# A change to a kernel

A Trainium2 kernel in raw Bass. Each change is traced through the code before it is run; then its result is given, and at the end why.

## The inputs

From the reference program:

~~~python
kernel_name = 'mk_gnn_resnorm_d1_gnn_r64_162c45'
_drawn_inputs = setup_inputs
def setup_inputs(seed: int=0):
    np.random.seed(seed)
    _w = jnp.asarray
    def _rec_inputs():
        import jax
        import jax.numpy as jnp
        _gk = jax.random.key(seed)
        x = -0.0003713 + 1 * jax.random.normal(jax.random.fold_in(_gk, 1), (100000, 128), jnp.float32)
        src = jax.random.randint(jax.random.fold_in(_gk, 2), (50000,), 0, 100000, jnp.int32)
        dst = jax.random.randint(jax.random.fold_in(_gk, 3), (50000,), 0, 100000, jnp.int32)
        _o = jnp.argsort(dst, stable=True)
        src = src[_o]
        dst = dst[_o]
        edge_weight = jax.random.uniform(jax.random.fold_in(_gk, 12), (50000,), jnp.float32, 0.0, 1)
        return (x, src, dst, edge_weight)
    x, src, dst, edge_weight = _rec_inputs()
    def _L0_gnn_setup():
        import jax, jax.numpy as jnp
        import numpy as np
        N = 100000
        E = 12500
        D = 128
        key = jax.random.key(seed)
        ks = jax.random.split(key, 12)
        s = lambda fan_in: 1.0 / np.sqrt(fan_in)
        return {'h': jax.random.normal(ks[0], (N, D), dtype=jnp.float32), 'w': jax.random.uniform(ks[1], (E,), dtype=jnp.float32), 'src': jax.random.randint(ks[2], (E,), 0, N, dtype=jnp.int32), 'dst': jax.random.randint(ks[3], (E,), 0, N, dtype=jnp.int32), 'W1': jax.random.uniform(ks[4], (2 * D + 1, D), jnp.float32, -s(2 * D + 1), s(2 * D + 1)), 'b1': jnp.zeros((D,), jnp.float32), 'W2': jax.random.uniform(ks[5], (D, D), jnp.float32, -s(D), s(D)), 'b2': jnp.zeros((D,), jnp.float32), 'U1': jax.random.uniform(ks[6], (2 * D, D), jnp.float32, -s(2 * D), s(2 * D)), 'c1': jnp.zeros((D,), jnp.float32), 'U2': jax.random.uniform(ks[7], (D, D), jnp.float32, -s(D), s(D)), 'c2': jnp.zeros((D,), jnp.float32)}
    _L0_gnn_all = _L0_gnn_setup()
    _L0_gnn_in = {k: v for k, v in _L0_gnn_all.items() if k in ('W1', 'b1', 'W2', 'b2', 'U1', 'c1', 'U2', 'c2')}
    del _L0_gnn_all
    return {'x': x, 'src': src, 'dst': dst, 'edge_weight': edge_weight, 'L0_gnn_W1': _L0_gnn_in['W1'], 'L0_gnn_b1': _L0_gnn_in['b1'], 'L0_gnn_W2': _L0_gnn_in['W2'], 'L0_gnn_b2': _L0_gnn_in['b2'], 'L0_gnn_U1': _L0_gnn_in['U1'], 'L0_gnn_c1': _L0_gnn_in['c1'], 'L0_gnn_U2': _L0_gnn_in['U2'], 'L0_gnn_c2': _L0_gnn_in['c2']}
def setup_inputs(seed=0):
    import zlib
    import numpy as np
    out = dict(_drawn_inputs(seed))
    spreads = {'L0_gnn_b1': (0.0, 2.0),
     'L0_gnn_b2': (0.0, 0.725),
     'L0_gnn_c1': (0.0, 0.1),
     'L0_gnn_c2': (0.0, 0.1)}
    factors = {'edge_weight': 48.452, 'L0_gnn_W1': 2.964}
    for name, (base, spread) in spreads.items():
        noise = np.random.default_rng([zlib.crc32(name.encode()), seed]).standard_normal(out[name].shape)
        drawn = base * np.exp(spread * noise) if base else spread * noise
        out[name] = jnp.asarray(drawn.astype(out[name].dtype))
    for name, factor in factors.items():
        out[name] = (out[name] * factor).astype(out[name].dtype)
    return out
~~~

## The kernel

This version passes the check below.

~~~python
import numpy as np
import concourse.bass as bass
from concourse import mybir
from contextlib import ExitStack
P = 128
def build(nc, x, src, dst, edge_weight, W1, b1, W2, b2, U1, c1, U2, c2, out):
    f32, bf16, i32 = mybir.dt.float32, mybir.dt.bfloat16, mybir.dt.int32
    ALU, ACT = mybir.AluOpType, mybir.ActivationFunctionType
    ds = bass.ds
    N, D = x.shape
    E = src.shape[0]
    assert D == P
    EB = 512
    G = EB // P
    STEPS = -(-E // EB)
    NB = 2 * EB
    assert -(-N // NB) == STEPS
    RING = 4
    LONG = 8
    LAG = LONG - 1
    AHEAD = 1
    LEFT = STEPS % LONG
    ROUNDS = STEPS // LONG
    PE_ROUNDS = STEPS // RING
    assert LONG == 2 * RING and 1 <= LEFT < RING
    CH = -(-E // (P * P))
    EP = CH * P * P
    FULL = E // P
    REST = E - FULL * P
    CF = FULL // P
    RF = FULL - CF * P
    SKIP = 1 << 20
    NEG = -3.0e38
    EPS = 1e-5
    with ExitStack() as ctx:
        def sb(name, shape, dt=f32):
            return ctx.enter_context(nc.sbuf_tensor(name, shape, dt))
        def sem(name):
            return ctx.enter_context(nc.semaphore(name))
        mask_d = nc.dram_tensor("mask_d", (EP + 1,), bf16).ap()
        wpart_d = nc.dram_tensor("wpart_d", (CH * P, 3, 3, P), bf16).ap()
        part_d = nc.dram_tensor("part_d", (3, 2, D), bf16).ap()
        src_d, dst_d = (nc.dram_tensor(n, (E, 1), i32).ap() for n in ("src_d", "dst_d"))
        w_d = nc.dram_tensor("w_d", (E, 1), i32).ap()
        last_d = nc.dram_tensor("last_d", (STEPS, P, G * D), f32).ap()
        w1a, w1b, w2 = sb("w1a", [P, D]), sb("w1b", [P, D]), sb("w2", [P, D])
        u1a, u1b, u2 = sb("u1a", [P, D]), sb("u1b", [P, D]), sb("u2", [P, D])
        b1c, b2c, c1c, c1e, eps = (sb(n, [P, 1]) for n in ("b1c", "b2c", "c1c", "c1e", "eps"))
        eps2 = sb("eps2", [P, 1])
        mask0 = sb("mask0", [1, 1], bf16)
        ident = sb("ident", [P, P])
        row2 = sb("row2", [1, 2, D])
        part2 = sb("part2", [1, 3, 2, D], bf16)
        wc9 = sb("wc9", [P, D], bf16)
        c23 = sb("c23", [P, G * D], bf16)
        ones = sb("ones", [P, P], bf16)
        ints = sb("ints", [P, 3, CH, P], i32)
        wrow = sb("wrow", [P, CH, P])
        srcf, dstf, lastf, nowf, latef = (sb(n, [P, CH * P]) for n in ("srcf", "dstf", "lastf", "nowf", "latef"))
        limit = sb("limit", [P, CH * P], i32)
        flagp = sb("flagp", [P, 2])
        ones1 = sb("ones1", [P, 1])
        flags = sb("flags", [1, 2], i32)
        maskr = sb("maskr", [P, CH, P], bf16)
        wp = sb("wp", [P, CH, 3, P], bf16)
        src_t, dst_t, now_t, late_t = (sb(n, [P, CH * P], i32) for n in ("src_t", "dst_t", "now_t", "late_t"))
        CW = E // 16
        assert CW * 16 == E
        chunk = sb("chunk", [P, CW], i32)
        chunk_pos = sb("chunk_pos", [P, CW])
        before = sb("before", [P, CW])
        place = sb("place", [P, CH * P])
        place_i = sb("place_i", [P, CH * P], i32)
        count = sb("count", [P, CH * P])
        rank = sb("rank", [P, CH * P])
        moved = sb("moved", [P, 4], i32)
        gi = sb("gi", [P, RING, 2, G], i32)
        si = sb("si", [P, LONG, G], i32)
        li = sb("li", [P, RING, G], i32)
        xs = sb("xs", [P, RING, G, D])
        xd = sb("xd", [P, RING, G, D])
        mk = sb("mk", [P, RING, EB], bf16)
        w9 = sb("w9", [P, RING, EB], bf16)
        xn = sb("xn", [P, RING, 2 * G, D])
        on = sb("on", [P, RING, 2 * G, D])
        oe = sb("oe", [P, LONG, G, D])
        rs = sb("rs", [P, RING, G, D])
        xsT, xdT, h1, h2 = (sb(n, [P, EB]) for n in ("xsT", "xdT", "h1", "h2"))
        agg = sb("agg", [P, 2, EB])
        xnT = sb("xnT", [P, 2, EB])
        hn = sb("hn", [P, 2, EB])
        stats = sb("stats", [P, 3, G, 6])
        mv = sb("mv", [P, 3, G, 2])
        std = sb("std", [P, 3, G])
        rstd = sb("rstd", [P, 3, G])
        def bank(name):
            return ctx.enter_context(nc.psum_tensor(name, [P, EB], f32))
        pXs = bank("pXs")
        pXdH = bank("pXdH")
        pMU = bank("pMU")
        pZe = bank("pZe")
        pXn = bank("pXn")
        pHn = bank("pHn")
        pZn = [bank("pZn0"), bank("pZn1")]
        padded = sem("padded")
        consts_ok = sem("consts_ok")
        zeroed = sem("zeroed")
        ident_ok = sem("ident_ok")
        weights_in = sem("weights_in")
        rows_in = sem("rows_in")
        dst_in = sem("dst_in")
        edges_in = sem("edges_in")
        chain = sem("chain")
        sort_chain = sem("sort_chain")
        indices_ok = sem("indices_ok")
        scratch_ok = sem("scratch_ok")
        parts_ok = sem("parts_ok")
        parts_out = sem("parts_out")
        parts_in = sem("parts_in")
        scratch_out = sem("scratch_out")
        tables_T = sem("tables_T")
        b2u_done = sem("b2u_done")
        tables_ok = sem("tables_ok")
        c1e_ok = sem("c1e_ok")
        xn_in = [sem(f"xn_in{k}") for k in range(RING)]
        aux_in = [sem(f"aux_in{k}") for k in range(RING)]
        gathered = [sem(f"gathered{k}") for k in range(RING)]
        on_out = [sem(f"on_out{k}") for k in range(RING)]
        oe_out = [sem(f"oe_out{k}") for k in range(LONG)]
        gi_ok = sem("gi_ok")
        si_ok = sem("si_ok")
        li_ok = sem("li_ok")
        e_xT = sem("e_xT")
        e_h1 = sem("e_h1")
        e_msg = sem("e_msg")
        e_h2 = sem("e_h2")
        e_z = sem("e_z")
        n_xT = sem("n_xT")
        n_h = sem("n_h")
        n_z = sem("n_z")
        xsT_ok, xdT_ok = sem("xsT_ok"), sem("xdT_ok")
        h1_ok, h2_ok = sem("h1_ok"), sem("h2_ok")
        xnT_ok, hn_ok = sem("xnT_ok"), sem("hn_ok")
        agg_ok = sem("agg_ok")
        added = sem("added")
        stat_ok = sem("stat_ok")
        var_ok = sem("var_ok")
        std_ok = sem("std_ok")
        rstd_ok = sem("rstd_ok")
        norm_ok = sem("norm_ok")
        scattered = [sem(f"scattered{k}") for k in range(LONG)]
        rs_in = [sem(f"rs_in{k}") for k in range(RING)]
        late_out = [sem(f"late_out{k}") for k in range(RING)]
        iota_ok = sem("iota_ok")
        flag_in = sem("flag_in")
        flag_sum = sem("flag_sum")
        flag_ok = sem("flag_ok")
        chunk_free = sem("chunk_free")
        chunk_in = sem("chunk_in")
        compared = sem("compared")
        counted = sem("counted")
        moved_free = sem("moved_free")
        moved_ok = sem("moved_ok")
        moved_out = sem("moved_out")
        sorted_in = sem("sorted_in")
        NW = 10
        block = ctx.enter_context(nc.Block())
        @block.sync
        def _(sp):
            cr = "(c r l) -> r c l"
            def load_list(t, a, n, done):
                sp.dma_start(t[:, 0:CF, :], a[0:CF * P * P].rearrange(cr, r=P, l=P)).then_inc(done, 16)
                sp.dma_start(t[0:RF, CF, :], a[CF * P * P:FULL * P].rearrange("(r l) -> r l", l=P)).then_inc(done, 16)
                sp.dma_start(t[RF:RF + 1, CF, 0:n - FULL * P], a[FULL * P:n].rearrange("(r l) -> r l", r=1)
                             ).then_inc(done, 16)
            def load_edges(src, dst, weight, dst_done, done):
                load_list(ints[:, 1], dst, E, dst_done)
                load_list(ints[:, 2], dst[1:E], E - 1, dst_done)
                load_list(ints[:, 0], src, E, done)
                load_list(wrow[:, :, :].bitcast(i32), weight, E, done)
            sp.wait_ge(padded, 1)
            load_edges(src, dst, edge_weight.bitcast(i32), dst_in, edges_in)
            sp.dma_start(row2[0:1, 0, :], W1[2 * D:2 * D + 1, :]).then_inc(rows_in, 16)
            sp.dma_start(row2[0:1, 1, :], c2.rearrange("(a d) -> a d", a=1)).then_inc(rows_in, 16)
            for t, a in ((w1a, W1[0:D, :]), (w1b, W1[D:2 * D, :]), (u1a, U1[0:D, :]), (w2, W2[:, :]),
                         (u2, U2[:, :]), (u1b, U1[D:2 * D, :])):
                sp.dma_start(t[:, :], a).then_inc(weights_in, 16)
            for t, a in ((b1c, b1), (b2c, b2), (c1c, c1), (c1e, c1)):
                sp.dma_start(t[:, :], a.rearrange("(d a) -> d a", a=1)).then_inc(weights_in, 16)
            sp.wait_ge(flag_ok, 1)
            unsorted = sp.value_load(flags[0:1, 0:1])
            with sp.If(unsorted > 0):
                with sp.Fori(0, E // CW) as c:
                    sp.wait_ge(chunk_free, c + 1)
                    sp.dma_start(chunk[:, :], dst[ds(c * CW, CW)].rearrange("(a e) -> a e", a=1)
                                 .broadcast_to([P, CW])).then_inc(chunk_in, 16)
                sp.wait_ge(moved_out, 16 * 3 * CH * P)
                load_edges(*(t.rearrange("e a -> (e a)") for t in (src_d, dst_d, w_d)), sorted_in, sorted_in)
            def node_load(i, u):
                k, step, turn = u % RING, LONG * i + u, 2 * i + u // RING
                first = step * NB
                if isinstance(i, int):
                    first = min(first, N - NB)
                if not isinstance(i, int) or turn > 0:
                    sp.wait_ge(added, 3 * (step - RING) + 2)
                sp.dma_start(xn[:, k], x[ds(first, NB), :].rearrange("(p g) d -> p g d", p=P)
                             ).then_inc(xn_in[k], 16)
            def aux_load(i, u):
                k, step, turn = u % RING, LONG * i + u, 2 * i + u // RING
                if not isinstance(i, int) or turn > 0:
                    sp.wait_ge(agg_ok, step - RING + 1)
                sp.dma_start(mk[:, k], mask_d[ds(step * EB, EB)].rearrange("(a e) -> a e", a=1)
                             .broadcast_to([P, EB])).then_inc(aux_in[k], 16)
                sp.dma_start(w9[0:9, k].rearrange("q (t l) -> q t l", l=P),
                             wpart_d[ds(step * G, G)].rearrange("t c a l -> (c a) t l")).then_inc(aux_in[k], 16)
            def stores(i, u):
                k, step = u % RING, LONG * i + u
                sp.wait_ge(norm_ok, 3 * step + 2)
                p0 = (step * NB - (N - NB)) // (2 * G) if isinstance(i, int) and (step + 1) * NB > N else 0
                sp.dma_start(out[ds(step * NB, NB - p0 * 2 * G), :].rearrange("(p g) d -> p g d", g=2 * G),
                             on[p0:P, k]).then_inc(on_out[k], 16)
                with sp.If(late > 0):
                    sp.wait_ge(norm_ok, 3 * step + 3)
                    sp.dma_start(last_d[ds(step, 1)].rearrange("a p f -> (a p) f"),
                                 oe[:, u].rearrange("p g d -> p (g d)")).then_inc(oe_out[u], 16)
                with sp.Else():
                    sp.sem_inc(oe_out[u], 16)
            assert (STEPS * NB - N) % (2 * G) == 0
            node_load(0, 0)
            node_load(0, 1)
            sp.wait_ge(zeroed, 1)
            sp.wait_ge(parts_ok, 1)
            sp.dma_start(part_d.rearrange("(o c) k d -> o (c k d)", o=1),
                         part2[0:1].rearrange("p c k d -> p (c k d)")).then_inc(parts_out, 16)
            sp.wait_ge(parts_out, 16)
            for c in range(3):
                sp.dma_start(wc9[3 * c:3 * c + 3, :],
                             part_d[c, 0:1, :].broadcast_to([3, D])).then_inc(parts_in, 16)
            sp.dma_start(c23[0:3, :].rearrange("c (g d) -> c g d", g=G),
                         part_d[:, 1:2, :].broadcast_to([3, G, D])).then_inc(parts_in, 16)
            sp.wait_ge(scratch_out, 16 * 5)
            aux_load(0, 0)
            aux_load(0, 1)
            sp.wait_ge(flag_ok, 2)
            late = sp.value_load(flags[0:1, 1:2])
            def step_of(i, u):
                j, v = i + (u + 2) // LONG, (u + 2) % LONG
                if not isinstance(i, int) or LONG * j + v < STEPS:
                    node_load(j, v)
                    aux_load(j, v)
                stores(i, u)
            for u in range(LONG):
                step_of(0, u)
            with sp.Fori(1, ROUNDS - 1) as i:
                for u in range(LONG):
                    step_of(i, u)
            for u in range(LONG):
                step_of(ROUNDS - 1, u)
            for u in range(LEFT):
                step_of(ROUNDS, u)
            for j in range(LONG):
                sp.wait_ge(oe_out[j], 16 * (ROUNDS + (j < LEFT)))
                sp.wait_ge(scattered[j], 16 * G * (ROUNDS + (j < LEFT)))
            def row_load(i, u):
                if not isinstance(i, int) or i > 0:
                    sp.wait_ge(late_out[u], 16 * G * i)
                sp.dma_start(rs[:, u].rearrange("p g d -> p (g d)"),
                             last_d[ds(RING * i + u, 1)].rearrange("a p f -> (a p) f")).then_inc(rs_in[u], 16)
            with sp.If(late > 0):
                for u in range(RING):
                    row_load(0, u)
                with sp.Fori(1, STEPS // RING) as i:
                    for u in range(RING):
                        row_load(i, u)
                for u in range(STEPS % RING):
                    row_load(STEPS // RING, u)
                for j in range(RING):
                    sp.wait_ge(late_out[j], 16 * G * (STEPS // RING + (j < STEPS % RING)))
        @block.gpsimd
        def _(pool):
            pool.memset(ident[:, :], 0.0).then_inc(ident_ok, 1)
            pool.memset(wc9[:, :], 0.0)
            pool.memset(c23[:, :], 0.0)
            pool.memset(w9[:, :, :], 0.0).then_inc(zeroed, 1)
            pool.wait_ge(ident_ok, 1)
            pool.affine_select(out=ident[:, :], in_=ident[:, :], compare_op=ALU.not_equal, fill=1.0, base=0,
                               pattern=[[-1, P]], channel_multiplier=1).then_inc(ident_ok, 1)
            for c in range(CH):
                last = pool.iota(limit[:, c * P:(c + 1) * P], pattern=[[0, P]],
                          base=(c * P + 1) * (NB // G) + AHEAD * NB, channel_multiplier=NB // G)
            last.then_inc(iota_ok, 1)
            pool.wait_ge(flag_ok, 1)
            unsorted = pool.value_load(flags[0:1, 0:1])
            with pool.If(unsorted > 0):
                for c in range(CH):
                    pool.iota(place_i[:, c * P:(c + 1) * P], pattern=[[1, P]], base=c * P * P,
                              channel_multiplier=P)
                pool.iota(chunk[:, :], pattern=[[1, CW]], base=0, channel_multiplier=0).then_inc(iota_ok, 1)
                pool.sem_inc(moved_free, 1)
                with pool.Fori(0, CH * P) as c:
                    pool.wait_ge(moved_ok, c + 1)
                    pool.nop(nofuse=True)
                    for k, t in ((1, src_d), (2, dst_d), (3, w_d)):
                        pool.indirect_dma_start(t[:, :], bass.IndirectOffsetOnAxis(ap=moved[:, 0:1], axis=0),
                                                moved[:, k:k + 1], None, bounds_check=E - 1, oob_is_err=False
                                                ).then_inc(moved_out, 16)
                    pool.wait_ge(moved_out, (c + 1) * 48)
                    pool.nop(nofuse=True)
                    pool.sem_inc(moved_free, 1)
            def gathers(i, u):
                k, step, turn = u % RING, LONG * i + u, 2 * i + u // RING
                reused = not isinstance(i, int) or turn > 0
                pool.wait_ge(gi_ok, step + 1)
                if reused:
                    pool.wait_ge(e_xT, step - RING + 1)
                pool.nop(nofuse=True)
                for j in range(G):
                    pool.indirect_dma_start(xs[:, k, j, :], None, x[:, :],
                                            bass.IndirectOffsetOnAxis(ap=gi[:, k, 0, j:j + 1], axis=0)
                                            ).then_inc(gathered[k], 16)
                if reused:
                    pool.wait_ge(added, 3 * (step - RING) + 3)
                    pool.nop(nofuse=True)
                for j in range(G):
                    pool.indirect_dma_start(xd[:, k, j, :], None, x[:, :],
                                            bass.IndirectOffsetOnAxis(ap=gi[:, k, 1, j:j + 1], axis=0)
                                            ).then_inc(gathered[k], 16)
            def scatters(i, u):
                step = LONG * i + u
                pool.wait_ge(si_ok, step + 1)
                pool.wait_ge(norm_ok, 3 * step + 3)
                if not isinstance(i, int) or step + AHEAD < STEPS:
                    pool.wait_ge(on_out[(u + AHEAD) % RING], 16 * (2 * i + (u + AHEAD) // RING + 1))
                pool.nop(nofuse=True)
                for j in range(G):
                    pool.indirect_dma_start(out[:, :], bass.IndirectOffsetOnAxis(ap=si[:, u, j:j + 1], axis=0),
                                            oe[:, u, j, :], None, bounds_check=N - 1, oob_is_err=False
                                            ).then_inc(scattered[u], 16)
            for u in range(LAG):
                gathers(0, u)
            for j in range(AHEAD):
                pool.wait_ge(on_out[j], 16)
            gathers(0, LAG)
            scatters(0, 0)
            with pool.Fori(1, ROUNDS) as i:
                for u in range(LONG):
                    gathers(i, u)
                    scatters(i - (u < LAG), (u - LAG) % LONG)
            for u in range(LEFT):
                gathers(ROUNDS, u)
                scatters(ROUNDS - 1, (u - LAG) % LONG)
            for step in range(STEPS - LAG, STEPS):
                scatters(step // LONG, step % LONG)
            for j in range(LONG):
                pool.wait_ge(scattered[j], 16 * G * (ROUNDS + (j < LEFT)))
            def late_scatters(i, u):
                pool.wait_ge(li_ok, RING * i + u + 1)
                pool.wait_ge(rs_in[u], 16 * (i + 1))
                pool.nop(nofuse=True)
                for j in range(G):
                    pool.indirect_dma_start(out[:, :], bass.IndirectOffsetOnAxis(ap=li[:, u, j:j + 1], axis=0),
                                            rs[:, u, j, :], None, bounds_check=N - 1, oob_is_err=False
                                            ).then_inc(late_out[u], 16)
            pool.wait_ge(flag_ok, 2)
            late = pool.value_load(flags[0:1, 1:2])
            with pool.If(late > 0):
                with pool.Fori(0, STEPS // RING) as i:
                    for u in range(RING):
                        late_scatters(i, u)
                for u in range(STEPS % RING):
                    late_scatters(STEPS // RING, u)
                for j in range(RING):
                    pool.wait_ge(late_out[j], 16 * G * (STEPS // RING + (j < STEPS % RING)))
        @block.tensor
        def _(pe):
            def flag_count(k):
                pe.wait_ge(flag_in, k + 1)
                nc.tensor.matmul(pHn[0:1, k:k + 1], flagp[:, k:k + 1], ones1[:, :], start=True, stop=True
                                 ).then_inc(flag_sum, 1)
            def turn_tables(k, pair):
                pe.wait_ge(indices_ok, k + 1)
                for bk, t in pair:
                    for c in range(CH):
                        nc.tensor.transpose(bk[:, c * P:(c + 1) * P], t[:, c * P:(c + 1) * P], ident[:, :]
                                            ).then_inc(tables_T, 1)
            pe.wait_ge(consts_ok, 1)
            flag_count(0)
            pe.wait_ge(ident_ok, 2)
            turn_tables(0, ((pXs, srcf), (pXdH, dstf)))
            flag_count(1)
            turn_tables(1, ((pMU, nowf), (pXn, latef)))
            pe.wait_ge(weights_in, 16 * NW)
            nc.tensor.matmul(pZe[:, 0:1], u1b[:, :], b2c[:, :], start=True, stop=True).then_inc(b2u_done, 1)
            pe.wait_ge(tables_ok, 4)
            pe.wait_ge(flag_ok, 2)
            def transpose_edges(i, u):
                pe.wait_ge(gathered[u], 16 * 2 * G * (i + 1))
                for bk, t in ((pXs, xs), (pXdH, xd)):
                    for j in range(G):
                        last = nc.tensor.transpose(bk[:, j * P:(j + 1) * P], t[:, u, j, :], ident[:, :])
                last.then_inc(e_xT, 1)
            def transpose_nodes(i, u, b):
                if b == 0:
                    pe.wait_ge(xn_in[u], 16 * (i + 1))
                else:
                    pe.wait_ge(xnT_ok, 2 * (RING * i + u) + 1)
                for j in range(G):
                    last = nc.tensor.transpose(pXn[:, j * P:(j + 1) * P], xn[:, u, b * G + j, :], ident[:, :])
                last.then_inc(n_xT, 1)
            def message_hidden(i, u):
                step = RING * i + u
                pe.wait_ge(aux_in[u], 32 * (i + 1))
                pe.wait_ge(xsT_ok, step + 1)
                pe.wait_ge(xdT_ok, step + 1)
                nc.tensor.matmul(pXdH[:, :], wc9[:, :], w9[:, u, :], start=True, stop=False)
                nc.tensor.matmul(pXdH[:, :], w1a[:, :], xsT[:, :], start=False, stop=False)
                nc.tensor.matmul(pXdH[:, :], w1b[:, :], xdT[:, :], start=False, stop=True).then_inc(e_h1, 1)
            def messages(i, u):
                pe.wait_ge(h1_ok, RING * i + u + 1)
                nc.tensor.matmul(pMU[:, :], w2[:, :], h1[:, :], start=True, stop=True).then_inc(e_msg, 1)
            def update_hidden(i, u):
                pe.wait_ge(agg_ok, RING * i + u + 1)
                nc.tensor.matmul(pMU[:, :], u1a[:, :], xdT[:, :], start=True, stop=False)
                nc.tensor.matmul(pMU[:, :], u1b[:, :], agg[:, u % 2, :], start=False, stop=True).then_inc(e_h2, 1)
            def updates(bk, hT, done):
                nc.tensor.matmul(bk[:, :], ones[:, :], c23[:, :], start=True, stop=False)
                for j in range(G):
                    last = nc.tensor.matmul(bk[:, j * P:(j + 1) * P], hT[:, j * P:(j + 1) * P], u2[:, :],
                                            start=False, stop=(j == G - 1))
                last.then_inc(done, 1)
            def node_hidden(i, u, b):
                pe.wait_ge(xnT_ok, 2 * (RING * i + u) + b + 1)
                nc.tensor.matmul(pHn[:, :], u1a[:, :], xnT[:, b, :], start=True, stop=True).then_inc(n_h, 1)
            def node_updates(i, u, b, first):
                step = RING * i + u
                pe.wait_ge(hn_ok, 2 * step + b + 1)
                if not first:
                    pe.wait_ge(added, 3 * (step - 1) + b + 1)
                updates(pZn[b], hn[:, b, :], n_z)
            def edge_updates(i, u, first):
                step = RING * i + u
                pe.wait_ge(h2_ok, step + 1)
                if not first:
                    pe.wait_ge(added, 3 * (step - 1) + 3)
                updates(pZe, h2[:, :], e_z)
            def step_of(i, u, first=False, last=False):
                j, v = i + (u + 1) // RING, (u + 1) % RING
                message_hidden(i, u)
                transpose_nodes(i, u, 1)
                node_hidden(i, u, 0)
                messages(i, u)
                node_updates(i, u, 0, first)
                node_hidden(i, u, 1)
                update_hidden(i, u)
                node_updates(i, u, 1, first)
                if not last:
                    transpose_edges(j, v)
                    transpose_nodes(j, v, 0)
                edge_updates(i, u, first)
            pe.wait_ge(c1e_ok, 1)
            pe.wait_ge(parts_in, 16 * 4)
            transpose_edges(0, 0)
            transpose_nodes(0, 0, 0)
            for u in range(RING):
                step_of(0, u, first=(u == 0))
            with pe.Fori(1, PE_ROUNDS) as i:
                for u in range(RING):
                    step_of(i, u)
            for u in range(LEFT):
                step_of(PE_ROUNDS, u, last=(u == LEFT - 1))
        @block.scalar
        def _(act):
            def gather_rows(i, u):
                k, turn = u % RING, 2 * i + u // RING
                if not isinstance(i, int) or turn > 0:
                    act.wait_ge(gathered[k], 16 * 2 * G * turn)
                col = (LONG * i + u) * G
                nc.scalar.copy(gi[:, k, 0, :], src_t[:, ds(col, G)])
                nc.scalar.copy(gi[:, k, 1, :], dst_t[:, ds(col, G)]).then_inc(gi_ok, 1)
            def scatter_rows(i, u):
                if not isinstance(i, int) or i > 0:
                    act.wait_ge(scattered[u], 16 * G * i)
                nc.scalar.copy(si[:, u, :], now_t[:, ds((LONG * i + u) * G, G)]).then_inc(si_ok, 1)
            act.wait_ge(consts_ok, 1)
            nc.scalar.activation(eps2[:, :], eps[:, :], ACT.Sqrt)
            act.wait_ge(tables_ok, 2)
            for u in range(RING):
                gather_rows(0, u)
            act.wait_ge(scratch_ok, 1)
            for c in range(3):
                act.dma_start(wpart_d[:, c].rearrange("(c r) a l -> r c (a l)", r=P),
                              wp[:, :, :, :].rearrange("r c a l -> r c (a l)")).then_inc(scratch_out, 16)
            act.dma_start(mask_d[1:1 + EP].rearrange("(c r l) -> r c l", r=P, l=P), maskr[:, :, :]
                          ).then_inc(scratch_out, 16)
            act.dma_start(mask_d[0:1].rearrange("(a b) -> a b", a=1), mask0[0:1, :]).then_inc(scratch_out, 16)
            act.wait_ge(c1e_ok, 1)
            act.wait_ge(weights_in, 16 * NW)
            act.wait_ge(tables_ok, 4)
            def edge_rows_T(i, u):
                step = LONG * i + u
                act.wait_ge(e_xT, step + 1)
                nc.scalar.copy(xsT[:, :], pXs[:, :]).then_inc(xsT_ok, 1)
                nc.scalar.copy(xdT[:, :], pXdH[:, :]).then_inc(xdT_ok, 1)
            def node_rows_T(i, u, b):
                act.wait_ge(n_xT, 2 * (LONG * i + u) + b + 1)
                nc.scalar.copy(xnT[:, b, :], pXn[:, :]).then_inc(xnT_ok, 1)
            def node_relu(i, u, b):
                act.wait_ge(n_h, 2 * (LONG * i + u) + b + 1)
                nc.scalar.activation(hn[:, b, :], pHn[:, :], ACT.Relu, bias=c1c[:, :]).then_inc(hn_ok, 1)
            def root(i, u, b):
                act.wait_ge(var_ok, 3 * (LONG * i + u) + b + 1)
                nc.scalar.activation(std[:, b, :], mv[:, b, :, 1], ACT.Sqrt, bias=eps[:, :]).then_inc(std_ok, 1)
            def step_of(i, u, last=False):
                step = LONG * i + u
                j, v = i + (u + 1) // LONG, (u + 1) % LONG
                step_before = (i - 1, LONG - 1) if u == 0 else (i, u - 1)
                if isinstance(i, int) and step == 0:
                    step_before = None
                act.wait_ge(e_h1, step + 1)
                nc.scalar.activation(h1[:, :], pXdH[:, :], ACT.Relu, bias=b1c[:, :]).then_inc(h1_ok, 1)
                if step_before:
                    root(*step_before, 2)
                node_rows_T(i, u, 1)
                node_relu(i, u, 0)
                node_relu(i, u, 1)
                root(i, u, 0)
                act.wait_ge(e_h2, step + 1)
                nc.scalar.activation(h2[:, :], pMU[:, :], ACT.Relu, bias=c1e[:, :]).then_inc(h2_ok, 1)
                if not last:
                    edge_rows_T(j, v)
                    node_rows_T(j, v, 0)
                scatter_rows(i, u)
                if not isinstance(i, int) or LONG * i + u + RING < STEPS:
                    gather_rows(i + (u + RING) // LONG, (u + RING) % LONG)
                root(i, u, 1)
            edge_rows_T(0, 0)
            node_rows_T(0, 0, 0)
            for u in range(LONG):
                step_of(0, u)
            with act.Fori(1, ROUNDS - 1) as i:
                for u in range(LONG):
                    step_of(i, u)
            for u in range(LONG):
                step_of(ROUNDS - 1, u)
            for u in range(LEFT):
                step_of(ROUNDS, u, last=(u == LEFT - 1))
            root(ROUNDS, LEFT - 1, 2)
            def late_rows(i, u):
                if not isinstance(i, int) or i > 0:
                    act.wait_ge(late_out[u], 16 * G * i)
                nc.scalar.copy(li[:, u, :], late_t[:, ds((RING * i + u) * G, G)]).then_inc(li_ok, 1)
            act.wait_ge(flag_ok, 2)
            late = act.value_load(flags[0:1, 1:2])
            with act.If(late > 0):
                for u in range(RING):
                    late_rows(0, u)
                with act.Fori(1, STEPS // RING) as i:
                    for u in range(RING):
                        late_rows(i, u)
                for u in range(STEPS % RING):
                    late_rows(STEPS // RING, u)
        @block.vector
        def _(dve):
            links = [0]
            def link(ins):
                links[0] += 1
                ins.then_inc(chain, 1)
                dve.wait_ge(chain, links[0])
            sort_links = [0]
            def sort_link(ins):
                sort_links[0] += 1
                ins.then_inc(sort_chain, 1)
                dve.wait_ge(sort_chain, sort_links[0])
            nc.vector.memset(ints[:, 0, CF, :], 0)
            nc.vector.memset(ints[:, 1, CF, :], SKIP)
            nc.vector.memset(ints[:, 2, CF, :], SKIP)
            nc.vector.memset(wrow[:, CF, :], 0.0).then_inc(padded, 1)
            nc.vector.memset(eps[:, :], EPS)
            nc.vector.memset(ones1[:, :], 1.0)
            nc.vector.memset(mask0[:, :], NEG)
            nc.vector.memset(ones[:, :], 1.0).then_inc(consts_ok, 1)
            def three_parts(parts, rest):
                for a, part in enumerate(parts):
                    link(nc.vector.tensor_copy(part, rest))
                    if a < 2:
                        link(nc.vector.tensor_tensor(rest, rest, part, ALU.subtract))
            dve.wait_ge(dst_in, 16 * 6)
            dve.wait_ge(consts_ok, 1)
            flat = [ints[:, k].rearrange("r c l -> r (c l)") for k in range(3)]
            wflat = wrow[:, :, :].rearrange("r c l -> r (c l)")
            def flag(k, which):
                link(nc.vector.tensor_reduce(flagp[:, k:k + 1], which, mybir.AxisListType.X, ALU.max))
                dve.nop(nofuse=True)
                dve.sem_inc(flag_in, 1)
            def flag_integer(k):
                dve.wait_ge(flag_sum, k + 1)
                nc.vector.tensor_copy(flags[0:1, k:k + 1], pHn[0:1, k:k + 1]).then_inc(flag_ok, 1)
            link(nc.vector.tensor_tensor(lastf[:, :], flat[2], flat[1], ALU.is_lt))
            flag(0, lastf[:, :])
            flag_integer(0)
            dve.wait_ge(flag_ok, 1)
            dve.wait_ge(edges_in, 16 * 6)
            unsorted = dve.value_load(flags[0:1, 0:1])
            with dve.If(unsorted > 0):
                UNIT = 2.0 ** -16
                dve.wait_ge(iota_ok, 2)
                sort_link(nc.vector.memset(rank[:, :], 0.0))
                sort_link(nc.vector.tensor_copy(dstf[:, :], flat[1]))
                nc.vector.tensor_scalar(place[:, :], place_i[:, :], UNIT, None, ALU.mult)
                sort_link(nc.vector.tensor_scalar(chunk_pos[:, :], chunk[:, :], UNIT, None, ALU.mult))
                dve.nop(nofuse=True)
                dve.sem_inc(chunk_free, 1)
                with dve.Fori(0, E // CW) as c:
                    dve.wait_ge(chunk_in, 16 * (c + 1))
                    dve.nop(nofuse=True)
                    dve.sem_inc(counted, 1)
                    with dve.Fori(0, CH * P) as m:
                        dve.wait_ge(counted, c * (CH * P + 2) + m + 1)
                        nc.vector.scalar_tensor_tensor(out=before[:, :], in0=chunk[:, :],
                                                       scalar=dstf[:, ds(m, 1)], in1=chunk_pos[:, :],
                                                       op0=ALU.subtract, op1=ALU.add).then_inc(compared, 1)
                        dve.wait_ge(compared, c * (CH * P) + m + 1)
                        nc.vector.tensor_scalar(before[:, :], before[:, :], place[:, ds(m, 1)], None, ALU.is_lt,
                                                ALU.add, accum_out=count[:, ds(m, 1)]).then_inc(counted, 1)
                    dve.wait_ge(counted, (c + 1) * (CH * P + 2) - 1)
                    nc.vector.tensor_tensor(rank[:, :], rank[:, :], count[:, :], ALU.add)
                    nc.vector.tensor_scalar(place[:, :], place[:, :], -CW * UNIT, None, ALU.add).then_inc(counted, 1)
                    dve.wait_ge(counted, (c + 1) * (CH * P + 2))
                    dve.nop(nofuse=True)
                    dve.sem_inc(chunk_free, 1)
                sort_link(nc.vector.tensor_scalar(lastf[:, :], flat[1], float(SKIP), None, ALU.is_lt))
                sort_link(nc.vector.scalar_tensor_tensor(out=rank[:, :], in0=rank[:, :], scalar=float(-SKIP),
                                                         in1=lastf[:, :], op0=ALU.add, op1=ALU.mult))
                sort_link(nc.vector.tensor_scalar(rank[:, :], rank[:, :], float(SKIP), None, ALU.add))
                with dve.Fori(0, CH * P) as m:
                    dve.wait_ge(moved_free, m + 1)
                    nc.vector.tensor_copy(moved[:, 0:1], rank[:, ds(m, 1)])
                    nc.vector.tensor_copy(moved[:, 1:2], flat[0][:, ds(m, 1)])
                    nc.vector.tensor_copy(moved[:, 2:3], flat[1][:, ds(m, 1)])
                    nc.vector.tensor_copy(moved[:, 3:4].bitcast(f32), wflat[:, ds(m, 1)]).then_inc(moved_ok, 1)
                dve.wait_ge(sorted_in, 16 * 12)
                dve.nop(nofuse=True)
            nc.vector.tensor_copy(srcf[:, :], flat[0])
            nc.vector.tensor_scalar(dstf[:, :], flat[1], float(N - 1), None, ALU.min).then_inc(indices_ok, 1)
            link(nc.vector.tensor_tensor(lastf[:, :], flat[1], flat[2], ALU.not_equal))
            def tables(k, pair):
                for n, (t, bk) in enumerate(pair):
                    dve.wait_ge(tables_T, CH * (2 * k + n + 1))
                    nc.vector.tensor_copy(t[:, :], bk[:, 0:CH * P]).then_inc(tables_ok, 1)
            tables(0, ((src_t, pXs), (dst_t, pXdH)))
            dve.wait_ge(rows_in, 32)
            three_parts([part2[:, a] for a in range(3)], row2[:, :, :])
            dve.nop(nofuse=True)
            dve.sem_inc(parts_ok, 1)
            nc.vector.tensor_scalar(maskr[:, :, :].rearrange("r c l -> r (c l)"), lastf[:, :], NEG, None, ALU.mult)
            three_parts([wp[:, :, a, :] for a in range(3)], wrow[:, :, :])
            dve.nop(nofuse=True)
            dve.sem_inc(scratch_ok, 1)
            dve.wait_ge(iota_ok, 1)
            link(nc.vector.tensor_tensor(latef[:, :], flat[1], limit[:, :], ALU.is_ge))
            link(nc.vector.tensor_tensor(latef[:, :], latef[:, :], lastf[:, :], ALU.mult))
            nc.vector.tensor_tensor(nowf[:, :], lastf[:, :], latef[:, :], ALU.subtract)
            flag(1, latef[:, :])
            for t in (nowf, latef):
                link(nc.vector.scalar_tensor_tensor(out=t[:, :], in0=flat[1], scalar=float(-SKIP), in1=t[:, :],
                                                    op0=ALU.add, op1=ALU.mult))
                link(nc.vector.tensor_scalar(t[:, :], t[:, :], float(SKIP), None, ALU.add))
            dve.nop(nofuse=True)
            dve.sem_inc(indices_ok, 1)
            flag_integer(1)
            tables(1, ((now_t, pMU), (late_t, pXn)))
            dve.wait_ge(b2u_done, 1)
            dve.wait_ge(weights_in, 16 * NW)
            nc.vector.tensor_tensor(c1e[:, :], c1e[:, :], pZe[:, 0:1], ALU.add).then_inc(c1e_ok, 1)
            def running_max(i, u, first=False):
                step = LONG * i + u
                dve.wait_ge(e_msg, step + 1)
                if not first:
                    dve.wait_ge(agg_ok, step)
                nc.vector.tensor_tensor_scan(agg[:, u % 2, :], mk[:, u % RING, :], pMU[:, :],
                                             NEG if first else agg[:, (u + 1) % 2, EB - 1:EB],
                                             ALU.add, ALU.max).then_inc(agg_ok, 1)
            def result(u, b):
                k = u % RING
                if b < 2:
                    return on[:, k, b * G:(b + 1) * G, :], pZn[b], xn[:, k, b * G:(b + 1) * G, :]
                return oe[:, u], pZe, xd[:, k]
            def residual(i, u, b):
                z, bk, rows = result(u, b)
                batch = 3 * (LONG * i + u) + b
                if b < 2:
                    dve.wait_ge(n_z, 2 * (LONG * i + u) + b + 1)
                else:
                    dve.wait_ge(e_z, LONG * i + u + 1)
                turn = 2 * i + u // RING
                if b == 0 and (not isinstance(i, int) or turn > 0):
                    dve.wait_ge(on_out[u % RING], 16 * turn)
                if b == 2 and (not isinstance(i, int) or i > 0):
                    dve.wait_ge(oe_out[u], 16 * i)
                    dve.wait_ge(scattered[u], 16 * G * i)
                nc.vector.tensor_tensor(z, bk[:, :].rearrange("p (g d) -> p g d", g=G), rows, ALU.add
                                        ).then_inc(added, 1)
                dve.wait_ge(added, batch + 1)
                for g in range(G):
                    last = nc.vector.bn_stats(stats[:, b, g, :], z[:, g, :])
                last.then_inc(stat_ok, 1)
                dve.wait_ge(stat_ok, batch + 1)
                dve.nop(nofuse=True)
                for g in range(G):
                    last = nc.vector.bn_aggr(mv[:, b, g, :], stats[:, b, g, :])
                last.then_inc(var_ok, 1)
            def normalise(i, u, b):
                z, _, _ = result(u, b)
                batch = 3 * (LONG * i + u) + b
                dve.wait_ge(std_ok, batch + 1)
                nc.vector.reciprocal(rstd[:, b, :], std[:, b, :]).then_inc(rstd_ok, 1)
                dve.wait_ge(rstd_ok, batch + 1)
                for g in range(G):
                    last = nc.vector.tensor_scalar(z[:, g, :], z[:, g, :], mv[:, b, g, 0:1], rstd[:, b, g:g + 1],
                                                   ALU.subtract, ALU.mult)
                last.then_inc(norm_ok, 1)
            def step_of(i, u, first=False):
                running_max(i, u, first)
                residual(i, u, 0)
                residual(i, u, 1)
                normalise(i, u, 0)
                residual(i, u, 2)
                normalise(i, u, 1)
                normalise(i, u, 2)
            for u in range(LONG):
                step_of(0, u, first=(u == 0))
            with dve.Fori(1, ROUNDS) as i:
                for u in range(LONG):
                    step_of(i, u)
            for u in range(LEFT):
                step_of(ROUNDS, u)
_INS = ['x', 'src', 'dst', 'edge_weight', 'L0_gnn_W1', 'L0_gnn_b1', 'L0_gnn_W2', 'L0_gnn_b2',
        'L0_gnn_U1', 'L0_gnn_c1', 'L0_gnn_U2', 'L0_gnn_c2']
def kernel(**inputs):
    import concourse.bacc as _bacc
    from concourse.bass_utils import run_bass_kernel_spmd as _run
    nc = _bacc.Bacc("TRN2", target_bir_lowering=False, num_devices=1)
    arrays, args = {}, []
    for name in _INS:
        a = np.ascontiguousarray(inputs[name])
        arrays[f"in_{name}_dram"] = a
        args.append(nc.dram_tensor(f"in_{name}_dram", a.shape, mybir.dt.from_np(a.dtype), kind="ExternalInput").ap())
    x = inputs['x']
    args.append(nc.dram_tensor("out_0_dram", x.shape, mybir.dt.float32, kind="ExternalOutput").ap())
    build(nc, *args)
    r = _run(nc, [arrays], core_ids=[0])
    return r.results[0]["out_0_dram"]
~~~

## The check

Each version is built for the chip and then run in the instruction-level simulator with its race detector on. The run must end, and the outputs must be finite and agree with the reference within bounds. A version can fail by a data race, a semaphore race, a deadlock, NaN or inf, wrong values, a read of memory that it has not written, or a refusal by the build. The simulator fills memory that was never written with NaN and refuses most reads of bytes that still belong to an earlier tile. The race detector takes semaphore waits and drains, with what follows from them, as order. Queue order serves between TensorE's matmuls and transposes, except in the row-tile case below; on another engine it does not order a compute instruction's write after an earlier compute instruction's read, whatever the distance. It also counts as data races, when nothing orders them, two engines on one PSUM bank and 32-partition quadrant, reads included; two matmuls from different row tiles of one tiling mode into one bank and quadrant; and two Pool instructions in which different Q7 cores both read or both write the same 16 partitions, the cores being counted from each operand's start partition. A wait on an engine's compute instruction covers its earlier compute instructions. Most reads of SBUF or PSUM bytes last written under another tensor's name are refused, padding included.

## Change 1, to the kernel above

~~~diff
--- before.py
+++ after.py
@@ -17,7 +17,7 @@
     assert -(-N // NB) == STEPS
     RING = 4
     LONG = 8
-    LAG = LONG - 1
+    LAG = LONG - 3
     AHEAD = 1
     LEFT = STEPS % LONG
     ROUNDS = STEPS // LONG
~~~

### Trace

1. One hunk: `LAG = LONG - 1` becomes `LAG = LONG - 3`, from 7 to 5. `LAG` is read only in Pool code: the prologue `for u in range(LAG)`, `gathers(0, LAG)`, the `scatters(i - (u < LAG), (u - LAG) % LONG)` lines, and the tail `range(STEPS - LAG, STEPS)`. It touches the order of `gathered`, `scattered`, `xs`, `xd`, `oe`, `si`. No shapes or space change.

2. Constants: E = 50000, EB = 512, STEPS = 98, ROUNDS = 12, LEFT = 2, RING = 4, G = 4. The assertion on LONG and LEFT does not use LAG, so nothing in the builder's Python objects.

3. Prologue by hand. The loop gives gathers 0, 1, 2, 3, 4. Then `gathers(0, LAG)` is gather 5, and `scatters(0, 0)` is scatter 0. `pool.Fori(1, ROUNDS)` begins with `gathers(1, 0)`, which is step 8. Are gathers 6 and 7 issued anywhere? At LAG 7 the prologue covered 0 to 7; here no line issues 6 or 7.

4. Scatters by hand. At i=1, u=0: `scatters(0, (0-5)%8)` is step 3. u=1..4 give 4..7, u=5..7 give 8..10. In the middle trip i=6 they are 43..50. At i=11 they are 83..90, LEFT gives 91 and 92, the tail gives 93..97. Steps 1 and 2 are never scattered; the other end closes exactly.

5. Who needs gather 6? PE runs `pe.wait_ge(gathered[u], 16 * 2 * G * (i + 1))`. Step 6 is i=1, u=2 there, so it needs `gathered[2]` at 256. Each gather of a step adds 8 × 16 = 128. Step 2 supplied 128. The next increments of `gathered[2]` come from step 10.

6. Can gather 10 run early enough to fill the count? It waits `gi_ok` at 11. Act raises that in its step 6, after `act.wait_ge(e_h1, 7)`, which needs PE's message_hidden(6), behind transpose_edges(6). Act's own `gather_rows` for step 10 also waits `gathered[2]` at 256. Gather 10 also waits `e_xT` at 7, the very increment that transpose_edges(6) makes. The cycle is closed.

7. Where exactly does Pool stop? Gather 8: `gi_ok` 9 comes in Act's step 4 with `gathered[0]` = 256 from steps 0 and 4; `e_xT` 5 and `added` 15 come from step 4. It passes. Scatter 3 needs `si_ok` 4, `norm_ok` 12 and `on_out[0]` 32 (store of step 4); these are reached. Gather 9 gets `gi_ok` 10 and `e_xT` 6, and issues its xs half. Its xd half waits `added` at 18. PE step 5 places `transpose_edges(j, v)` for step 6 before `edge_updates(i, u, first)`, so `e_z` for step 5 never rises, and `added` stays at 17. Scatter 4 is not reached.

8. Do the other engines offer a way out? DVE stops in residual(5, 2) on `e_z`; Act stops waiting on `e_xT` 7; SP stops on later `norm_ok` values. Only Pool increments `gathered`. All wait for ever.

9. What went with the skipped scatters? Their waits were `on_out[2]` at 16 and `on_out[3]` at 16. Scatter 3 now waits only `on_out[0]` at 32, the store of step 4. Does that cover the store of step 3, whose rows scatter 3 mostly overwrites? The Trainium skill's DMA page says completion is not FIFO per issuing engine. DVE waits for `on_out[3]` only in residual(7, 0), which is not reached. So scatter 3 and store 3 into `out` may lack an order: a possible race on DRAM rows.

10. Are the early refills safe? Gather 8 into slot 0 is held by `e_xT` 5 for xs and `added` 15 for xd, so both readers of step 4 are done. Gather 9's xs half is held by `e_xT` 6. Its increments of `gathered[1]` come after PE's wait for step 5, so no semaphore ambiguity there.

11. Weighing: the missing gathers 6 and 7 stop PE at step 6 on every schedule, independent of data. The store and scatter of step 3 precede it in time, but whether they are ordered is in doubt. A hang is the forecast, with a data race on `out` as the rival.

Verdict before the run: it deadlocks (chance of passing: 1 in 100).

### Result

The version deadlocked.

~~~text
DeadlockException: Deadlock detected!
simulate(): machine quiescent with 46 timeline(s) still parked — deadlock:
  core 0 I-1142: parked on SemWait { wait: SyncWait { sync_type: semaphore, id: 144, ant_name: Some("gi_ok"), wait_mode: sem_ge_reg, wait_value: None, wait_reg: Some("Pool_tmp_1138") }, receive_overhead_ns: 8 }
  core 0 I-202: parked on SemWait { wait: SyncWait { sync_type: semaphore, id: 167, ant_name: Some("norm_ok"), wait_mode: sem_ge_imm, wait_value: Some(17), wait_reg: None }, receive_overhead_ns: 0 }
  core 0 I-2233: parked on SemWait { wait: SyncWait { sync_type: semaphore, id: 130, ant_name: Some("gathered2"), wait_mode: sem_ge_reg, wait_value: None, wait_reg: Some("PE_tmp_2157") }, receive_overhead_ns: 29 }
  core 0 I-2666: parked on SemWait { wait: SyncWait { sync_type: semaphore, id: 147, ant_name: Some("e_xT"), wait_mode: sem_ge_imm, wait_value: Some(7), wait_reg: None }, receive_overhead_ns: 8 }
  core 0 I-2667: parked on DeviceAcquir
~~~

## Trying a fix

Trace steps 3, 5 and 6 found it. Instruction I-2233 waits on `gathered2`, which gather 6 should raise; I-2666 waits on `e_xT` 7. Pool waits on `gi_ok`, not on `added`. The list is cut. The repair issues gathers 6 and 7 and scatters 1 and 2, keeping `LAG` 5.

~~~diff
--- before.py
+++ after.py
@@ -341,6 +341,7 @@
             for j in range(AHEAD):
                 pool.wait_ge(on_out[j], 16)
-            gathers(0, LAG)
-            scatters(0, 0)
+            for u in range(LAG, LONG):
+                gathers(0, u)
+                scatters(0, u - LAG)
             with pool.Fori(1, ROUNDS) as i:
                 for u in range(LONG):
~~~

The prologue now issues gathers 0 to 7 and scatters 0 to 2, so the loop's gather 8 and scatter 3 continue both sequences, up to gather 97 and scatter 97. Scatter s follows gather s + 5 and waits for store s + 1, both within what the engines can reach. The remaining risk is a race on `out`: scatters now run nearer to later stores, but `limit` keeps their rows below those of store s + 2. Chance of passing: 92 in 100.

The patched version passed the check.

The run confirms that the patched version ends and raises no race; it was not run on a chip. The patch cures the fault, keeps `LAG` at 5 and gives up nothing of the change. By the code's waits, all eight gathers could also stand before scatters 0 to 2 (not run). "Scatter s waits for store s + 1" fails for scatter 97, as no store 98 exists; "Scatter s follows gather s + 5" fails for scatters 93 to 97, which follow gather 97.

## Why change 1 failed

The rule comes from the code: Pool's gathers alone raise `gathered`, so prologue, loop and tail together must issue every step. The loop opens with step 8 whatever `LAG` is. Before the change `gathers(0, LAG)` was step 7 and one scatter was enough, so the single pair closed both sequences. The waits can never be met, so a chip would hang too (not run).

The trace in hindsight. The forecast was right. Steps 3, 5 and 6 decided it. Step 7 is false in "Gather 9 gets `gi_ok` 10 and `e_xT` 6, and issues its xs half": four prologue rows plus those of Act steps 0 to 4 make `gi_ok` 9, and Act parks before writing the tenth, so gather 9 issues nothing. Step 10 repeats this in "Its increments of `gathered[1]` come after PE's wait for step 5"; there are none from gather 9. Step 9's possible race between the store and scatter of step 3 was not reported; "mostly overwrites" is false, since scatter 3 writes at most 512 rows and the store of step 3 writes 1024. In the patched version scatter 2 also waits for `on_out[3]` at 16 before scatter 3.

To carry over. When the lag constant of a software pipeline changes, list the step numbers that prologue, loop and tail issue, for the leading and the lagging operation, and check that each step occurs exactly once.
